# Attention phase rescheduled two steps deep: fourth working buffers, one subtract moved to GpSimd, residual added by accumulating DMA into x1

A Trainium2 kernel in raw Bass for eight cores, reviewed for correctness before it was run.

## The reference

~~~python
import numpy as np
import jax
import jax.numpy as jnp
def _softmax(x, axis=-1):
    return jax.nn.softmax(x, axis=axis)
def _gelu(x):
    return jax.nn.gelu(x, approximate=True)
def _silu(x):
    return jax.nn.silu(x)
def _sigmoid(x):
    return jax.nn.sigmoid(x)
def _layernorm(x, axis=-1, eps=1e-5):
    m = jnp.mean(x, axis=axis, keepdims=True)
    v = jnp.var(x, axis=axis, keepdims=True)
    return (x - m) / jnp.sqrt(v + eps)
def _scatter_add(tgt, idx, src, axis=0):
    return tgt.at[idx].add(src)
def _segment_sum(src, seg, n):
    return jax.ops.segment_sum(src, seg, n)
kernel_name = 'mk_macaron_d1_jaxref_1024_40c268'
def setup_inputs(seed: int = 0):
    np.random.seed(seed)
    _w = jnp.asarray
    def _L0_attn_setup():
        import math
        import jax, jax.numpy as jnp
        import numpy as np
        D = 1024
        B, L = (4, 4096)
        def _linear(x, W, b):
            return jnp.einsum('bld,ed->ble', x, W) + b
        def _ma_k_activation(x, k=0.02):
            x = x / math.sqrt(x.shape[-1])
            return jax.nn.sigmoid(x * k)
        def _ma_q_activation(x):
            x = -x / math.sqrt(x.shape[-1])
            return -jnp.where(x >= 0, x, 0.02 * x)
        key = jax.random.key(seed)
        ks = jax.random.split(key, 9)
        s = 1.0 / math.sqrt(D)
        return {'x': jax.random.normal(ks[0], (B, L, D), dtype=jnp.float32), 'Wq1': jax.random.uniform(ks[1], (D, D), jnp.float32, -s, s), 'bq1': jax.random.uniform(ks[2], (D,), jnp.float32, -s, s), 'Wk1': jax.random.uniform(ks[3], (D, D), jnp.float32, -s, s), 'bk1': jax.random.uniform(ks[4], (D,), jnp.float32, -s, s), 'Wk2': jax.random.uniform(ks[5], (D, D), jnp.float32, -s, s), 'bk2': jax.random.uniform(ks[6], (D,), jnp.float32, -s, s), 'Wproj': jax.random.uniform(ks[7], (D, D), jnp.float32, -s, s), 'bproj': jax.random.uniform(ks[8], (D,), jnp.float32, -s, s)}
    _L0_attn_in = _L0_attn_setup()
    def _L0_ffn_setup():
        import jax, jax.numpy as jnp
        import numpy as np
        HIDDEN = 1024
        INNER = 4096
        def _weight_quant(w):
            scale = 1.0 / jnp.clip(jnp.mean(jnp.abs(w)), 1e-05)
            wq = jnp.clip(jnp.round(w * scale), -1.0, 1.0) / scale
            return w + jax.lax.stop_gradient(wq - w)
        def _act_quant(x):
            scale = 127.0 / jnp.clip(jnp.max(jnp.abs(x), axis=-1, keepdims=True), 1e-05)
            xq = jnp.clip(jnp.round(x * scale), -128.0, 127.0) / scale
            return x + jax.lax.stop_gradient(xq - x)
        def _bitlinear(x, w):
            return jnp.einsum('bsi,oi->bso', _act_quant(x), _weight_quant(w))
        key = jax.random.key(seed)
        k0, k1, k2, k3 = jax.random.split(key, 4)
        x = jax.random.normal(k0, (4, 2048, HIDDEN), dtype=jnp.float32)
        w_gate = jax.random.normal(k1, (INNER, HIDDEN), dtype=jnp.float32) / np.sqrt(HIDDEN)
        w_up = jax.random.normal(k2, (INNER, HIDDEN), dtype=jnp.float32) / np.sqrt(HIDDEN)
        w_down = jax.random.normal(k3, (HIDDEN, INNER), dtype=jnp.float32) / np.sqrt(INNER)
        return {'x': x, 'w_gate': w_gate, 'w_up': w_up, 'w_down': w_down}
    _L0_ffn_in = _L0_ffn_setup()
    _d = {
        "L0_attn_x": _L0_attn_in["x"],
        "L0_attn_Wq1": _L0_attn_in["Wq1"],
        "L0_attn_bq1": _L0_attn_in["bq1"],
        "L0_attn_Wk1": _L0_attn_in["Wk1"],
        "L0_attn_bk1": _L0_attn_in["bk1"],
        "L0_attn_Wk2": _L0_attn_in["Wk2"],
        "L0_attn_bk2": _L0_attn_in["bk2"],
        "L0_attn_Wproj": _L0_attn_in["Wproj"],
        "L0_attn_bproj": _L0_attn_in["bproj"],
        "L0_ffn_w_gate": _L0_ffn_in["w_gate"],
        "L0_ffn_w_up": _L0_ffn_in["w_up"],
        "L0_ffn_w_down": _L0_ffn_in["w_down"],
    }
    _x0 = _d["L0_attn_x"]
    _d["L0_attn_x"] = jax.random.normal(jax.random.fold_in(jax.random.key(seed), 1), (8, 4096, 1024), dtype=_x0.dtype)
    del _x0
    return _d
def reference(L0_attn_x, L0_attn_Wq1, L0_attn_bq1, L0_attn_Wk1, L0_attn_bk1, L0_attn_Wk2, L0_attn_bk2, L0_attn_Wproj, L0_attn_bproj, L0_ffn_w_gate, L0_ffn_w_up, L0_ffn_w_down):
    def _L0_attn_ref(x, Wq1, bq1, Wk1, bk1, Wk2, bk2, Wproj, bproj):
        import math
        import jax, jax.numpy as jnp
        import numpy as np
        D = 1024
        B, L = (4, 4096)
        def _linear(x, W, b):
            return jnp.einsum('bld,ed->ble', x, W) + b
        def _ma_k_activation(x, k=0.02):
            x = x / math.sqrt(x.shape[-1])
            return jax.nn.sigmoid(x * k)
        def _ma_q_activation(x):
            x = -x / math.sqrt(x.shape[-1])
            return -jnp.where(x >= 0, x, 0.02 * x)
        V = x
        K = jnp.exp(_linear(x, Wk1, bk1))
        K_cum = jnp.cumsum(K, axis=1) + 1e-06
        S = jnp.cumsum(K * V, axis=1) / K_cum
        Q = jax.nn.sigmoid(_linear(x, Wq1, bq1))
        O_ar = S * Q
        zero = jnp.zeros_like(x[:, :1, :])
        E = jnp.concatenate([zero, V[:, 1:, :] - O_ar[:, :-1, :]], axis=1)
        qk2_in = jnp.concatenate([zero, x[:, :-1, :]], axis=1)
        K2 = _ma_k_activation(_linear(qk2_in, Wk2, bk2))
        S2 = jnp.cumsum(K2 * E, axis=1)
        Q2 = _ma_q_activation(Q)
        Q2 = jnp.concatenate([zero, Q2[:, :-1, :]], axis=1)
        O_ma = S2 * Q2
        return _linear(O_ar + O_ma, Wproj, bproj)
    def _L0_ffn_ref(x, w_gate, w_up, w_down):
        import jax, jax.numpy as jnp
        import numpy as np
        HIDDEN = 1024
        INNER = 4096
        def _weight_quant(w):
            scale = 1.0 / jnp.clip(jnp.mean(jnp.abs(w)), 1e-05)
            wq = jnp.clip(jnp.round(w * scale), -1.0, 1.0) / scale
            return w + jax.lax.stop_gradient(wq - w)
        def _act_quant(x):
            scale = 127.0 / jnp.clip(jnp.max(jnp.abs(x), axis=-1, keepdims=True), 1e-05)
            xq = jnp.clip(jnp.round(x * scale), -128.0, 127.0) / scale
            return x + jax.lax.stop_gradient(xq - x)
        def _bitlinear(x, w):
            return jnp.einsum('bsi,oi->bso', _act_quant(x), _weight_quant(w))
        gate = jax.nn.silu(_bitlinear(x, w_gate))
        up = _bitlinear(x, w_up)
        return _bitlinear(gate * up, w_down)
    x = L0_attn_x
    x = x + 0.5 * _L0_ffn_ref(_layernorm(x, axis=-1), L0_ffn_w_gate, L0_ffn_w_up, L0_ffn_w_down)
    x = x + _L0_attn_ref(_layernorm(x, axis=-1), L0_attn_Wq1, L0_attn_bq1, L0_attn_Wk1, L0_attn_bk1, L0_attn_Wk2, L0_attn_bk2, L0_attn_Wproj, L0_attn_bproj)
    x = x + 0.5 * _L0_ffn_ref(_layernorm(x, axis=-1), L0_ffn_w_gate, L0_ffn_w_up, L0_ffn_w_down)
    return x
~~~

## The kernel before

This version passed the check below.

Parts that the change does not touch are left out, as marked.

~~~python
import numpy as np
from contextlib import ExitStack
import concourse.bass as bass
import concourse.mybir as mybir
from concourse.bass_utils import run_bass_kernel_spmd
F32 = mybir.dt.float32
I32 = mybir.dt.int32
BF16 = mybir.dt.bfloat16
FP8 = mybir.dt.float8e4
AF = mybir.ActivationFunctionType
ALU = mybir.AluOpType
AXX = mybir.AxisListType.X
MAGIC = 12582912.0
K2SCALE = float(np.float32(0.02)) / 32.0
EPS_LN = 1e-5
EPS_KC = 1e-6
EPS_Q = 1e-5
D = 1024
INNER = 4096
CT = 256
AT = 512
NP = 16
RING = 28
class Sem:
    def __init__(self, st, nc, name):
        self.h = st.enter_context(nc.semaphore(name))
        self.n = 0
class Eng:
# ... lines 29 to 34 left out
    def need(self, *toks):
        top = {}
        for t in toks:
            if t is None:
                continue
            for s, v in (t if isinstance(t, list) else [t]):
                if self.past.get(s, 0) < v and top.get(s, 0) < v:
                    top[s] = v
        todo = list(top.items())
        for s, v in todo:
            self.past[s] = v
        if self.pend is not None:
            self.e.wait_ge(self.pend[0].h, self.pend[1])
            self.pend = None
        if self.attach and todo:
            self.pend = todo.pop()
        for s, v in todo:
            self.e.wait_ge(s.h, v)
    def quiet(self, ins):
        if self.pend is not None:
            ins.wait_op(self.pend[0].h, self.pend[1], "sem-ge")
            self.pend = None
        return ins
# ... lines 58 to 64 left out
def build_nc(L=4096):
    NC = L // CT
    NA = L // AT
    nc = bass.Bass("TRN2", target_bir_lowering=False)
    x_hbm = nc.dram_tensor("x", [L, D], F32, kind="ExternalInput")
    y_hbm = nc.dram_tensor("y", [L, D], F32, kind="ExternalOutput")
    wq1t = nc.dram_tensor("wq1t", [D, D], F32, kind="ExternalInput")
    wk1t = nc.dram_tensor("wk1t", [D, D], F32, kind="ExternalInput")
    wk2t = nc.dram_tensor("wk2t", [D, D], F32, kind="ExternalInput")
    wpt = nc.dram_tensor("wpt", [D, D], F32, kind="ExternalInput")
    wgt = nc.dram_tensor("wgt", [D, INNER], F32, kind="ExternalInput")
    wut = nc.dram_tensor("wut", [D, INNER], F32, kind="ExternalInput")
    wdt = nc.dram_tensor("wdt", [INNER, D], F32, kind="ExternalInput")
    bq1 = nc.dram_tensor("bq1", [D], F32, kind="ExternalInput")
    bk1 = nc.dram_tensor("bk1", [D], F32, kind="ExternalInput")
    bk2 = nc.dram_tensor("bk2", [D], F32, kind="ExternalInput")
    bpr = nc.dram_tensor("bpr", [D], F32, kind="ExternalInput")
    x1_hbm = nc.dram_tensor("x1s", [L, D], F32, kind="Internal")
    x2_hbm = nc.dram_tensor("x2s", [L, D], F32, kind="Internal")
    tern_hbm = [nc.dram_tensor(f"tern{i}", [128, 32768], FP8, kind="Internal") for i in range(3)]
    st = ExitStack()
    sem = lambda n: Sem(st, nc, n)
    PE = Eng(st, nc, nc.tensor, "cT", False)
    V = Eng(st, nc, nc.vector, "cV", True)
    S = Eng(st, nc, nc.scalar, "cS", True)
    G = Eng(st, nc, nc.gpsimd, "cG", False)
    SP = Eng(st, nc, nc.sync, "cY", False)
    te, ve, se, ge, sy = nc.tensor, nc.vector, nc.scalar, nc.gpsimd, nc.sync
    def dma(q, s, out, in_, *toks):
        q.need(*toks)
        q.e.dma_start(out=out, in_=in_).then_inc(s.h, 16)
        s.n += 16
        return (s, s.n)
    BASE = 16512
    KB = 1024
# ... lines 100 to 102 left out
    O_WG, O_WU, O_WD = 0, 32 * KB, 64 * KB
    WG = at("wg8", [128, 8, INNER], FP8, O_WG)
    WU = at("wu8", [128, 8, INNER], FP8, O_WU)
    WD = at("wd8", [128, 32, D], FP8, O_WD)
    O_H = 96 * KB
    ring_base = [12]
    def ring(c, p):
        return (c * NP + p + ring_base[0]) % RING
    hring = at("hring", [128, RING * 2, CT], F32, O_H)
    hs = [hring[:, 2 * i:2 * i + 2, :] for i in range(RING)]
    hq = [hring[:, 2 * i, :].bitcast(BF16).rearrange("p (a b) -> p a b", a=2) for i in range(RING)]
    o = O_H + RING * 2048
    O_XR = o
    xr = [at(f"xr{i}", [128, D], F32, o + i * 4096) for i in range(2)]
# ... lines 117 to 120 left out
    o += 6144
    tq = [at(f"tq{i}", [128, 2, CT], I32, o + i * 2048) for i in range(2)]
    o += 4096
    s2b = [at(f"s2b{i}", [128, CT], F32, o + i * 1024) for i in range(2)]
    o += 2048
    O_KEEP = o
# ... lines 127 to 171 left out
    kcc, kvc, s2c = sm[:, 152:160], sm[:, 160:168], sm[:, 168:176]
    oac, tqc = sm[:, 176:184], sm[:, 184:192]
    rs_tab = sm[:, 192:224]
    nm_tab = sm[:, 224:256]
# ... lines 176 to 178 left out
    ps = st.enter_context(nc.psum_tensor("ps", [128, 8, 512], F32))
    psb = ps[:, :, :].bitcast(BF16)
    bank = lambda b: ps[:, b, :]
    free = [[] for _ in range(8)]
    d_xp = [sem("d_xp0"), sem("d_xp1")]
    xp_free = [None, None]
    slot_off = ([O_WU + i * 8192 for i in range(4)] + [O_WD + i * 8192 for i in range(4)]
                + [O_H + i * 8192 for i in range(7)] + [O_XR])
    slots = [at(f"stg{i}", [128, 2048], F32, a) for i, a in enumerate(slot_off)]
    slot_tok = [None] * 16
    d_slot = [sem(f"d_sl{i}") for i in range(16)]
    srcs = [wgt, wut, wdt]
    dsts = [WG, WU, WD]
    def piece_src(m, j):
        if m < 2:
            ob, icg = divmod(j, 2)
            return bass.AP(srcs[m], icg * 4 * 128 * INNER + ob * 512,
                           [[INNER, 128], [128 * INNER, 4], [1, 512]])
        return bass.AP(srcs[m], j * 2 * 128 * D, [[D, 128], [128 * D, 2], [1, D]])
    def piece_dst(m, j):
        if m < 2:
            ob, icg = divmod(j, 2)
            return dsts[m][:, icg * 4:icg * 4 + 4, ob * 512:(ob + 1) * 512]
        return dsts[m][:, 2 * j:2 * j + 2, :]
    def shaped(ap, m):
        return ap.rearrange("p (a b) -> p a b", a=4 if m < 2 else 2)
    def load_piece(m, j, k):
        return dma(SP, d_slot[k], shaped(slots[k][:, :], m), piece_src(m, j), slot_tok[k])
    gate_tok = [load_piece(0, j, j) for j in range(16)]
    x0_tok = [dma(S, d_xp[t2], xp[t2][:, :], x_hbm.ap()[t2 * 128:(t2 + 1) * 128, :]) for t2 in range(2)]
    iop = at("iop", [128, 128], F32, O_KEEP + 12288)
    iof = at("iof", [128, 128], F32, O_KEEP + 12800)
    G.did(ge.iota(iop[:, :], [[0, 128]], channel_multiplier=1, allow_small_or_imprecise_dtypes=True))
    t_iota = G.did(ge.iota(iof[:, :], [[1, 128]], channel_multiplier=0,
                           allow_small_or_imprecise_dtypes=True))
    V.need(t_iota)
# ... lines 215 to 222 left out
    V.did(ve.memset(sm[:, 152:184], 0.0))
    t_const = V.did(ve.memset(tqc, -1.0))
    d_b = sem("d_b")
    for i, b in enumerate((bq1, bk1, bk2)):
        se.dma_start(out=bsb[:, 8 * i:8 * i + 8], in_=b.ap().rearrange("(j p) -> p j", p=128),
                     allow_slow_non_contiguous=True).then_inc(d_b.h, 16)
        d_b.n += 16
# ... lines 230 to 235 left out
    bh = [at(f"bh{i}", [1, D], BF16, O_KEEP + 18432 + i * 2048) for i in range(3)]
    d_bp = sem("d_bp")
    t = dma(S, d_bp, brow[:, :], bpr.ap()[None, :])
    V.need(t)
    t = V.did(ve.tensor_copy(out=bh[0][:, :], in_=brow[:, :]))
    V.need(t)
    t = V.did(ve.tensor_tensor(out=brem[:, :], in0=brow[:, :], in1=bh[0][:, :], op=ALU.subtract))
    V.need(t)
    t = V.did(ve.tensor_copy(out=bh[1][:, :], in_=brem[:, :]))
    V.need(t)
    t = V.did(ve.tensor_tensor(out=brow[:, :], in0=brem[:, :], in1=bh[1][:, :], op=ALU.subtract))
    V.need(t)
    t_bh = V.did(ve.tensor_copy(out=bh[2][:, :], in_=brow[:, :]))
    t_bp3 = [dma(SP, d_bp, bp3[i:i + 1, :], bh[i][:, :], t_bh) for i in range(3)][-1]
    def newton(var, vv, y, tmp):
        t = V.did(ve.tensor_scalar(out=vv, in0=var, scalar1=EPS_LN, scalar2=None, op0=ALU.add))
        V.need(t)
        t = V.did(ve.tensor_scalar(out=smi[:, 0:2], in0=vv.bitcast(I32), scalar1=1, scalar2=None,
                                   op0=ALU.logical_shift_right))
        V.need(t)
        t = V.did(ve.tensor_scalar(out=y.bitcast(I32), in0=smi[:, 0:2], scalar1=-1.0,
                                   scalar2=float(0x5F3759DF), op0=ALU.mult, op1=ALU.add))
        for _ in range(3):
            V.need(t)
# ... lines 260 to 264 left out
            t = V.did(ve.scalar_tensor_tensor(out=y, in0=tmp, scalar=1.5, in1=y,
                                              op0=ALU.add, op1=ALU.mult))
            yield
        return t
    t_abs = {}
    abs_scr = at("absscr", [128, 2048], BF16, O_XR + 8192)
    abs_free = [None]
    def abs_piece(m, j, k, tok, scr):
        S.need(tok, t_const, abs_free[0] if scr is not None else None)
        t = S.did(se.activation(out=slots[k][:, :] if scr is None else scr[:, :], in_=slots[k][:, :],
                                func=AF.Abs, accum_out=asum[m][:, j:j + 1], saturate=False))
# ... lines 276 to 327 left out
    tab_tok = {}
    def prep(c, src, first_tok, tl=None):
        for t2 in range(0 if tl else 2):
            tl = tl or []
# ... lines 332 to 408 left out
    cu_tok, cg_tok, aq_tok, s2_done = {}, {}, {}, {}
    def ffn_phase(src, dst, first_tok, stats, extra, gate_of, wd_of, enter):
        pp_free = [enter] * 3
        hs_free = [enter] * RING
# ... lines 413 to 421 left out
        def gu(c, p):
# ... lines 423 to 442 left out
            return tg, tu, k
        def two(ap):
            return ap.rearrange("p (a b) -> p a b", a=2)
        def gate_mul(c, p, tg, k):
# ... lines 447 to 529 left out
        def load_resid(c):
            for t2 in range(2):
                r0 = c * CT + t2 * 128
                xr_tok[c, t2] = dma(SP, d_xr[t2], xr[t2][:, :], src.ap()[r0:r0 + 128, :], xr_free[t2],
                                    half_tok.get((15, t2)),
                                    first_tok(2 * c + t2))
        def down(c, t2, pr):
            sl = ring(c, pr)
            if pr == 0:
# ... lines 539 to 585 left out
        for c in range(NC + 1):
# ... lines 587 to 594 left out
            for p in range(NP):
# ... lines 596 to 620 left out
                for _ in range(q_at[p]):
                    nq = next(qg, nq)
                if c < NC:
                    up_mul(c, p, tsl, b, tu, k)
                    prev = (c, p, b)
                    nstep[0] += 1
                if p == 0 and c > 0:
                    t_m = s2_transpose(c - 1, t_m)
                if p == 1:
                    if c > 0:
                        s2_spread(c - 1, t_m)
                    if old is not None:
                        down_evac(*old)
                        old = None
                while evac:
                    t2 = evac.pop(0)
                    if t2 == 1 and c < NC:
                        old = (c - 1, 1)
                    else:
                        down_evac(c - 1, t2)
                for _ in range(prep_at[p]):
                    next(pg, None)
                extra(c, p, 2)
            for _ in pg:
                pass
            while dl:
                t2, pr = dl.pop(0)
                down(c - 1, t2, pr)
                if pr == NP - 1:
                    if t2 == 1 and c < NC:
                        old = (c - 1, 1)
                    else:
                        down_evac(c - 1, t2)
    no_tok = lambda ti: None
    pg0 = prep(0, x_hbm, no_tok, x0_tok)
    for j in range(16):
        abs_piece(0, j, j, gate_tok[j], abs_scr)
        for _ in range((0, 0, 0, 0, 2, 2, 2, 2, 2, 2, 2, 1, 0, 0, 0, 0)[j]):
            next(pg0)
    t_mean[0] = mean_of(0)
    up_slot = {6: 8, 7: 9, 8: 10, 0: 11, 4: 12, 9: 13, 11: 14, 10: 15, 1: 4, 2: 5, 3: 6, 5: 7}
# ... lines 662 to 666 left out
    for j in range(4, 16):
        tern_piece(0, j, j, gate_tok[j])
        if j < 8:
            up_load(j + 8, j, None)
        else:
            up_load(*kept[j - 8], abs_scr)
    for i in range(8, 12):
# ... lines 674 to 678 left out
    def up_clamp(j):
        k = up_slot[j]
        piece_clamp(1, j, k)
        if j in (1, 2, 3, 5):
            n = {1: 12, 2: 13, 3: 14, 5: 15}[j]
            up_slot[n] = k
            up_tok[n] = load_piece(1, n, k)
    piece_scale(1, 0, up_slot[0], up_tok[0], False)
    piece_scale(1, 1, up_slot[1], up_tok[1], True)
    up_clamp(0)
    up_clamp(1)
    piece_scale(1, 2, up_slot[2], up_tok[2], True)
    for _ in pg0:
        pass
    dn_order = list(range(5, 16)) + list(range(5))
    dn_slot = dict(zip(dn_order, [8, 9, 10, 15, 8, 9, 10, 4, 8, 9, 4, 10, 15, 5, 6, 7]))
# ... lines 695 to 698 left out
    def dn_abs(i):
        j = dn_order[i]
        if i < 11:
            abs_piece(2, j, dn_slot[j], dn_tok[j], None)
        else:
            abs_free[0] = qx_free[0]
            abs_piece(2, j, dn_slot[j], dn_tok[j], abs_scr2)
# ... lines 706 to 708 left out
    load_at = {4: [0], 5: [1], 6: [2], 8: [3, 4], 9: [5], 10: [6, 7], 11: [13], 12: [12, 8, 14], 13: [9, 15],
               14: [11, 10]}
    def stage_free(sl):
        k = 8 + sl // 4
        return [t for t in (slot_tok[k], half_tok.get((k, 0)), half_tok.get((k, 1))) if t is not None]
    half = {(16, 0): xp[0], (16, 1): xp[1]}
    for k, off in ((15, O_XR), (10, O_H + 2 * 8192), (6, O_WD + 2 * 8192), (7, O_WD + 3 * 8192)):
        for i in range(2):
            half[k, i] = at(f"half{k}_{i}", [128, D], F32, off + i * 4096)
    d_half = {h: sem(f"d_hf{h[0]}_{h[1]}") for h in half}
    tile_at = dict(zip(range(10, 32), [(k, i) for k in (15, 16, 6, 10, 7, 15, 16, 15, 16, 15, 16) for i in range(2)]))
    tile_tok = {}
    def tile_load(n):
        h = tile_at[n]
        before = half_tok.get(h, xp_free[h[1]] if h[0] == 16 else slot_tok[h[0]])
        tile_tok[n] = dma(SP, d_half[h], half[h][:, :], wdt.ap()[n * 128:(n + 1) * 128, :], before)
    def tile_scale(n, on_act):
        h = tile_at[n]
        half_tok[h] = tern_scale(half[h][:, :], 2, on_act, tile_tok[n])
    def tile_clamp(n):
        h = tile_at[n]
        t = tern_clamp(WD[:, n, :], half[h][:, :], lambda ap: ap, half_tok[h], over(2, n // 2))
        half_tok[h] = t
        if h[0] == 16:
            xp_free[h[1]] = t
        t_tern[2, n // 2] = [t] + (t_tern[2, n // 2] if n % 2 else [])
        later = [i for i in tile_at if i > n and tile_at[i] == h]
        if later:
            tile_load(later[0])
# ... lines 738 to 744 left out
    def start_extra(c, p, k):
        s16 = c * NP + p
        if c < 2 and k == 2:
            for i in abs_at.get(s16, ()):
                dn_abs(i)
            for i in load_at.get(s16, ()):
                dn_load(i)
        if c == 0 and k == 1:
            if p + 3 < 16 and p + 3 < 10:
                piece_scale(1, p + 3, up_slot[p + 3], up_tok[p + 3], True)
            elif p + 2 < 16 and p + 2 >= 10:
                piece_scale(1, p + 2, up_slot[p + 2], up_tok[p + 2], False)
            if p + 2 < 16:
                up_clamp(p + 2)
        if c == 1:
            if p == 0 and k == 2:
                tile_load(12)
                tile_load(13)
            if k == 1:
                if p == 3:
                    t_mean[2] = mean_of(2)
                for j in kept_at.get(p, ()):
                    piece_scale(2, j, dn_slot[j], dn_tok[j], True)
                for n in tiles_at.get(p, ()):
                    tile_scale(n, True)
                for j in kept_at.get(p - 1, ()):
                    kept_clamp(j)
                for n in tiles_at.get(p - 1, ()):
                    tile_clamp(n)
            if p == 11 and k == 0:
                for n in range(24, 32):
                    tile_scale(n, False)
                    tile_clamp(n)
        if k == 2 and (c, p) in ((2, 2), (2, 8), (3, 2)):
            m = len(t_store)
            t_store.append(dma(SP, sem(f"d_t{m}"), tern_hbm[m].ap(), dsts[m][:, :, :].rearrange("p a b -> p (a b)"),
                               sum([t_tern[m, j] for j in range(16)], [])))
        if c == NC - 1 and k == 2:
            if p == 2:
                clear_x.extend([PE.now(), V.now(), S.now()])
# ... lines 785 to 787 left out
            if p == 7:
                w_load(0, PE.now(), t_store[0])
                w_load(1, PE.now(), t_store[1])
        if c == NC and k == 2:
            if p == 0:
                w_load(2, PE.now())
                w_load(3, PE.now())
            if p == 1:
                clear_v.extend([PE.now(), V.now(), S.now()])
                x_col(0)
            if 4 <= p < 12:
                x_turn(0, p - 4)
    def gate_a(c, p):
        return sum([t_tern[m, j] for m in range(2) for j in (p // 2 * 2, p // 2 * 2 + 1)], []) if c == 0 else None
    end_a, clear_x, clear_v = [], [], []
    wg_b = at("wgb", [128, 8, 2 * D], BF16, O_WG)
    wu_b = at("wub", [128, 8, 2 * D], BF16, O_WU)
    wk_t, wk2_t = wg_b[:, :, 0:D], wg_b[:, :, D:2 * D]
    wq_t, wp_t = wu_b[:, :, 0:D], wu_b[:, :, D:2 * D]
    OB = [at(f"ob{i}", [128, 8, AT], BF16, O_WD + i * 8192) for i in range(2)]
    XR = [at(f"xrb{i}", [128, D], F32, O_WD + 16 * KB + i * 4096) for i in range(2)]
    OA = [at(f"oa{i}", [128, AT + 1], F32, O_WD + 24 * KB + i * 2080) for i in range(3)]
    KB_ = [at(f"kb{i}", [128, AT], F32, O_H + i * 2048) for i in range(3)]
    KV = [at(f"kv{i}", [128, AT], F32, O_H + 6144 + i * 2048) for i in range(3)]
    K2 = [at(f"kk{i}", [128, AT], F32, O_H + 12288 + i * 2048) for i in range(3)]
    EB = [at(f"eb{i}", [128, AT], F32, O_H + 18432 + 8224 + i * 2048) for i in range(2)]
    XNT = [at(f"xnt{i}", [128, 8, AT + 1], BF16, a) for i, a in enumerate((O_XR + 8192, O_H + 18432))]
    VB = [at(f"vb{i}", [128, AT], F32, O_H + 32 * KB + i * 2048) for i in range(12)]
    TQ = [at(f"tqa{i}", [128, AT + 1], F32, O_XR + i * 2080) for i in range(3)]
    XT = [at(f"xt{i}", [128, D], F32, O_KEEP + i * 4096) for i in range(4)]
    d_w = [sem(f"d_w{i}") for i in range(4)]
    w_tok = [None] * 4
    def w_load(i, *toks):
        w, src = ((wk_t, wk1t), (wq_t, wq1t), (wk2_t, wk2t), (wp_t, wpt))[i]
        w_tok[i] = dma(G, d_w[i], w, bass.AP(src, 0, [[D, 128], [128 * D, 8], [1, D]]), *toks)
    d_xt = [sem(f"d_xt{i}") for i in range(4)]
    d_res = [sem(f"d_res{i}") for i in range(2)]
    xt_free = [clear_x] * 4
    vb_free = [clear_v] * 12
    xnt_free = [clear_v, end_a]
    kb_free, kv_free, k2_free = [end_a] * 3, [end_a] * 3, [end_a] * 3
    tq_free, oa_free, eb_free = [end_a] * 3, [end_a] * 3, [end_a] * 2
    ob_free = [end_a, end_a]
    xr2_free = [end_a, end_a]
    vb_tok, xnt_tok, xt_tok, ob_tok, xr2_tok = {}, {}, {}, {}, {}
    col_tok = {}
    def x_load(c):
        for t4 in range(4):
            ti = 4 * c + t4
            xt_tok[c, t4] = dma(SP, d_xt[t4], XT[t4][:, :], x1_hbm.ap()[ti * 128:(ti + 1) * 128, :],
                                xt_free[t4], st_tok["x1s", ti])
    def x_norm(c, t4):
        ti = 4 * c + t4
        S.need(xt_tok[c, t4], tab_tok[ti // 2])
        xt_tok[c, t4] = S.did(se.activation(out=XT[t4][:, :], in_=XT[t4][:, :], func=AF.Identity,
                                            scale=rs_tab[:, ti:ti + 1], bias=nm_tab[:, ti:ti + 1]))
    def x_turn(c, dc):
        vi = (c * 8 + dc) % 12
        PE.need(free[6], [xt_tok[c, t4] for t4 in range(4)])
        for t4 in range(4):
            last = te.transpose(out=ps[:, 6, t4 * 128:(t4 + 1) * 128],
                                in_=XT[t4][:, dc * 128:(dc + 1) * 128], identity=ident[:, :])
        t = PE.did(last)
        if dc == 7:
            for t4 in range(4):
                xt_free[t4] = t
        S.need(t, vb_free[vi])
        vb_tok[c, dc] = S.did(se.copy(out=VB[vi][:, :], in_=bank(6)))
        S.need(xnt_free[c % 2], col_tok.get(c))
        t = S.did(se.copy(out=XNT[c % 2][:, dc, 1:AT + 1], in_=bank(6)))
        free[6] = [t]
        xnt_tok[c, dc] = t
    def x_col(c):
        if c == 0:
            G.need(clear_v)
            col_tok[c] = G.did(ge.memset(XNT[0][:, :, 0:1], 0.0))
        else:
            G.need(xnt_free[c % 2], [xnt_tok[c - 1, dc] for dc in range(8)])
            col_tok[c] = G.did(ge.tensor_copy(out=XNT[c % 2][:, :, 0:1],
                                              in_=XNT[(c - 1) % 2][:, :, AT:AT + 1]))
    state = {}
    def project(c, dc):
        s = c * 8 + dc
        b = s % 2
        toks = []
        xt_all = [xnt_tok[c, k] for k in range(8)]
        for wi, (w, off) in enumerate(((wk_t, 1), (wq_t, 1), (wk2_t, 0))):
            PE.need(free[2 * wi + b], w_tok[wi], xt_all, col_tok[c] if wi == 2 else None)
            for kc in range(8):
                last = te.matmul(out=bank(2 * wi + b), lhsT=w[:, kc, dc * 128:(dc + 1) * 128],
                                 rhs=XNT[c % 2][:, kc, off:off + AT], start=(kc == 0), stop=(kc == 7))
            toks.append(PE.did(last))
        if dc == 7:
            xnt_free[c % 2] = toks[2]
        return toks
    def evac_proj(c, dc, toks):
        s = c * 8 + dc
        r, b = s % 3, s % 2
        S.need(toks[0], kb_free[r], t_bias)
        tk = S.did(se.activation(out=KB_[r][:, :], in_=bank(b), func=AF.Exp, bias=bsb[:, 8 + dc:9 + dc]))
        free[b] = [tk]
        G.need(tq_free[r], state.get(("tqc", dc)))
        tc = G.did(ge.tensor_copy(out=TQ[r][:, 0:1], in_=tqc[:, dc:dc + 1]))
        S.need(toks[1], tq_free[r])
        tq_ = S.did(se.activation(out=TQ[r][:, 1:AT + 1], in_=bank(2 + b), func=AF.Tanh, scale=0.5,
                                  bias=bsb[:, dc:dc + 1]))
        free[2 + b] = [tq_]
        G.need(tq_, tc)
        tqn = G.did(ge.tensor_copy(out=tqc[:, dc:dc + 1], in_=TQ[r][:, AT:AT + 1]))
        state["tqc", dc] = tqn
        S.need(toks[2], k2_free[r])
        t2 = S.did(se.activation(out=K2[r][:, :], in_=bank(4 + b), func=AF.Tanh, scale=0.5 * K2SCALE,
                                 bias=bsb[:, 16 + dc:17 + dc]))
        free[4 + b] = [t2]
        state["tq", s] = [tq_, tc, tqn]
        state["k2", s] = t2
        state["k", s] = tk
    def sums(c, dc):
        s = c * 8 + dc
        r = s % 3
        vi = s % 12
        V.need(state["k", s], vb_tok[c, dc], kv_free[r])
        t = V.did(ve.tensor_tensor(out=KV[r][:, :], in0=KB_[r][:, :], in1=VB[vi][:, :], op=ALU.mult))
        yield
        V.need(state.get(("kcc", dc)))
        tk = V.did(ve.tensor_tensor_scan(out=KB_[r][:, :], data0=KB_[r][:, :], data1=KB_[r][:, :],
                                         initial=kcc[:, dc:dc + 1], op0=ALU.add, op1=ALU.bypass))
        G.need(tk)
        tkc = G.did(ge.tensor_copy(out=kcc[:, dc:dc + 1], in_=KB_[r][:, AT - 1:AT]))
        state["kcc", dc] = tkc
        yield
        V.need(t, state.get(("kvc", dc)))
        tv = V.did(ve.tensor_tensor_scan(out=KV[r][:, :], data0=KV[r][:, :], data1=KV[r][:, :],
                                         initial=kvc[:, dc:dc + 1], op0=ALU.add, op1=ALU.bypass))
        G.need(tv)
        tvc = G.did(ge.tensor_copy(out=kvc[:, dc:dc + 1], in_=KV[r][:, AT - 1:AT]))
        state["kvc", dc] = tvc
        state["sums", s] = (tk, tkc, tv, tvc)
        yield
    def recip(c, dc):
        s = c * 8 + dc
        r = s % 3
        tk, tkc, tv, tvc = state["sums", s]
        S.need(tk, tkc)
        t = S.did(se.activation(out=KB_[r][:, :], in_=KB_[r][:, :], func=AF.Ln, scale=2.0, bias=c_2eps))
        S.need(t)
        state["rk", s] = S.did(se.activation(out=KB_[r][:, :], in_=KB_[r][:, :], func=AF.Exp, scale=-1.0))
    def mix(c, dc):
        s = c * 8 + dc
        r, e, vi = s % 3, s % 2, s % 12
        tk, tkc, tv, tvc = state["sums", s]
        V.need(state["rk", s], tv, tvc)
        t = V.did(ve.tensor_tensor(out=KV[r][:, :], in0=KV[r][:, :], in1=KB_[r][:, :], op=ALU.mult))
        kb_free[r] = t
        G.need(oa_free[r], state.get(("oac", dc)))
        toc = G.did(ge.tensor_copy(out=OA[r][:, 0:1], in_=oac[:, dc:dc + 1]))
        yield
        V.need(t, state["tq", s], oa_free[r])
        to = V.did(ve.scalar_tensor_tensor(out=OA[r][:, 1:AT + 1], in0=TQ[r][:, 1:AT + 1], scalar=1.0,
                                           in1=KV[r][:, :], op0=ALU.add, op1=ALU.mult))
        kv_free[r] = [to, tvc]
        G.need(to, toc)
        ton = G.did(ge.tensor_copy(out=oac[:, dc:dc + 1], in_=OA[r][:, AT:AT + 1]))
        state["oac", dc] = ton
        yield
        V.need(to, toc, eb_free[e])
        t = V.did(ve.tensor_tensor(out=EB[e][:, :], in0=VB[vi][:, :], in1=OA[r][:, 0:AT], op=ALU.subtract))
        vb_free[vi] = t
        if c == 0:
            V.need(t)
            t = V.did(ve.memset(EB[e][:, 0:1], 0.0))
        yield
        V.need(t, state["k2", s])
        t = V.did(ve.scalar_tensor_tensor(out=K2[r][:, :], in0=K2[r][:, :], scalar=1.0, in1=EB[e][:, :],
                                          op0=ALU.add, op1=ALU.mult))
        yield
        V.need(t, state.get(("s2c", dc)))
        t = V.did(ve.tensor_tensor_scan(out=K2[r][:, :], data0=K2[r][:, :], data1=K2[r][:, :],
                                        initial=s2c[:, dc:dc + 1], op0=ALU.add, op1=ALU.bypass))
        G.need(t)
        tsc = G.did(ge.tensor_copy(out=s2c[:, dc:dc + 1], in_=K2[r][:, AT - 1:AT]))
        state["s2c", dc] = tsc
        yield
        V.need(t)
        t = V.did(ve.scalar_tensor_tensor(out=EB[e][:, :], in0=TQ[r][:, 0:AT], scalar=1.0, in1=K2[r][:, :],
                                          op0=ALU.add, op1=ALU.mult))
        k2_free[r] = [t, tsc]
        tq_free[r] = [t, state["tq", s][2]]
        yield
        V.need(t, ob_free[c % 2])
        t = V.did(ve.scalar_tensor_tensor(out=OB[c % 2][:, dc, :], in0=EB[e][:, :], scalar=K2SCALE / 4.0,
                                          in1=OA[r][:, 1:AT + 1], op0=ALU.mult, op1=ALU.add))
        eb_free[e] = t
        oa_free[r] = [t, ton]
        ob_tok[c, dc] = t
        yield
    def resid2(c, t4):
        ti = 4 * c + t4
        xr2_tok[c, t4] = dma(SP, d_res[t4 % 2], XR[t4 % 2][:, :], x1_hbm.ap()[ti * 128:(ti + 1) * 128, :],
                             xr2_free[t4 % 2])
    def out_proj(c, u, b):
        t4, hf = divmod(u, 2)
        PE.need(free[b], w_tok[3], t_bp3, t_const, [ob_tok[c, k] for k in range(8)])
        PE.quiet(te.matmul(out=bank(b), lhsT=on3[:, :], rhs=bp3[:, hf * 512:(hf + 1) * 512],
                           start=True, stop=False))
        for kc in range(8):
            last = te.matmul(out=bank(b), lhsT=OB[c % 2][:, kc, t4 * 128:(t4 + 1) * 128],
                             rhs=wp_t[:, kc, hf * 512:(hf + 1) * 512], start=False, stop=(kc == 7))
        t = PE.did(last)
        if u == 7:
            ob_free[c % 2] = t
        return t
    def out_evac(c, u, t, b):
        t4, hf = divmod(u, 2)
        ti = 4 * c + t4
        sl = XR[t4 % 2][:, hf * 512:(hf + 1) * 512]
        V.need(t, xr2_tok[c, t4])
        t = V.did(ve.tensor_tensor(out=sl, in0=bank(b), in1=sl, op=ALU.add))
        free[b] = [t]
        if hf == 1:
            xr2_free[t4 % 2] = dma(SP, d_st[t4 % 2], x2_hbm.ap()[ti * 128:(ti + 1) * 128, :],
                                   XR[t4 % 2][:, :], t)
            st_tok["x2s", ti] = xr2_free[t4 % 2]
    ffn_phase(x_hbm, x1_hbm, no_tok, True, start_extra, gate_a, lambda pr: t_tern[2, pr], abs_free[0])
    end_a += [PE.now(), V.now(), S.now(), G.now(), (d_st[0], d_st[0].n), (d_st[1], d_st[1].n)] + t_store
    d_rw = [sem(f"d_rw{i}") for i in range(7)]
    r_tok = {}
    def t_load(i, k, w, c0, c1, *toks):
        r_tok[k] = dma(SP, d_rw[i], w[:, :, c0:c1],
                       tern_hbm[0 if w is WG else 1].ap().rearrange("p (a b) -> p a b", a=8)[:, :, c0:c1], *toks)
    x2_tok = lambda ti: st_tok["x2s", ti]
    units = []
    pg2 = iter(())
    for s in range(NA * 8 + 1):
        c, dc = divmod(s, 8)
        live = c < NA
        if live:
            if dc == 0 and c + 1 < NA:
                x_load(c + 1)
            if c == NA - 1 and dc == 0:
                dead = [PE.now()]
                xp_free[0] = xp_free[1] = dead
                xd_free[0] = qx_free[0] = aq_free[0] = PE.now()
                pg2 = prep(0, x2_hbm, x2_tok)
            pj = project(c, dc)
            pj_end = PE.now()
        un = None
        if units and s >= units[0][2]:
            un = units.pop(0)
            if un[1] % 2 == 0:
                resid2(un[0], un[1] // 2)
            tw = out_proj(un[0], un[1], 7)
        if c == NA - 1 and dc in (3, 7):
            if dc == 7:
                resid2(c, 0)
            h0 = 0 if dc == 3 else D
            t_load(0 + dc // 4, ("g", dc // 4), WG, h0, h0 + D, pj_end, t_store[0])
            t_load(2 + dc // 4, ("u", dc // 4), WU, h0, h0 + D, pj_end, t_store[1])
        mg, sg = iter(()), iter(())
        if s > 0:
            recip(*divmod(s - 1, 8))
            mg = mix(*divmod(s - 1, 8))
        if live:
            evac_proj(c, dc, pj)
            sg = sums(c, dc)
        next(mg, None)
        next(sg, None)
        next(mg, None)
        next(sg, None)
        next(mg, None)
        if un is not None:
            out_evac(un[0], un[1], tw, 7)
        next(mg, None)
        next(sg, None)
        for _ in mg:
            pass
        if s > 0 and (s - 1) % 8 == 7 and s - 1 < NA * 8 - 1:
            units += [((s - 1) // 8, u, s + 1) for u in range(8)]
        if live and c + 1 < NA:
            if dc < 4:
                x_norm(c + 1, dc)
            if dc == 3:
                x_col(c + 1)
            if dc >= 4:
                x_turn(c + 1, 2 * (dc - 4))
                x_turn(c + 1, 2 * (dc - 4) + 1)
        if c == NA - 1:
            for _ in range((1, 2, 2, 3, 3, 2, 2, 2)[dc]):
                next(pg2, None)
    resid2(NA - 1, 1)
    t_load(4, ("g", 2), WG, 2 * D, 4 * D, pj_end, t_store[0])
    for _ in pg2:
        pass
    end_b = [PE.now(), V.now(), S.now(), G.now(), (d_rw[0], 16), (d_rw[2], 16)]
    ring_base[0] = 20
    late_unit = {}
    def last_units(c, p, k):
        if c > 0 or k != 2 or not 1 <= p <= 4:
            return
        for i in range(2):
            u = 2 * p - 2 + i
            b = (7, 4, 5)[u % 3]
            if u % 2 == 0 and u > 2:
                resid2(NA - 1, u // 2)
            late_unit[u] = out_proj(NA - 1, u, b)
            out_evac(NA - 1, u, late_unit[u], b)
        if p == 4:
            t_load(5, ("u", 2), WU, 2 * D, 4 * D, PE.now(), t_store[1])
            r_tok["d"] = dma(SP, d_rw[6], WD[:, :, :].rearrange("p a b -> p (a b)"), tern_hbm[2].ap(),
                             t_store[2], PE.now(), end_b, [xr2_free[0], xr2_free[1]])
    def gate_c(c, p):
        if c > 0:
            return None
        k = min(p // 4, 2)
        return [r_tok["g", k], r_tok["u", k]]
    ffn_phase(x2_hbm, y_hbm, x2_tok, False, last_units, gate_c, lambda pr: r_tok["d"], end_b)
    for s in d_st:
        sy.wait_ge(s.h, s.n)
    st.close()
    return nc
def kernel(**inp):
    def f32c(a):
        return np.ascontiguousarray(np.asarray(a, dtype=np.float32))
    x = f32c(inp["L0_attn_x"])
    B, L, _ = x.shape
    wT = {
        "wq1t": f32c(np.asarray(inp["L0_attn_Wq1"]).T),
        "wk1t": f32c(np.asarray(inp["L0_attn_Wk1"]).T),
        "wk2t": f32c(np.asarray(inp["L0_attn_Wk2"]).T),
        "wpt": f32c(np.asarray(inp["L0_attn_Wproj"]).T),
        "wgt": f32c(np.asarray(inp["L0_ffn_w_gate"]).T),
# ... lines 1119 to 1131 left out
~~~

## The change

The change deepens the attention pipeline so that `mix` runs two steps behind `project`, which lets `recip` handle two channel blocks at once on odd steps. K, KV, K2 and TQ each get a fourth buffer. The `EB` subtract moves from the Vector engine to GpSimd. The output projection is evacuated by ScalarE and added into `x1_hbm` by an accumulating GpSimd DMA, so the second residual load and the `x2_hbm` tensor go away and the last FFN reads `x1_hbm`.

~~~diff
--- before.py
+++ after.py
@@ -79,9 +79,8 @@
     bk1 = nc.dram_tensor("bk1", [D], F32, kind="ExternalInput")
     bk2 = nc.dram_tensor("bk2", [D], F32, kind="ExternalInput")
     bpr = nc.dram_tensor("bpr", [D], F32, kind="ExternalInput")
     x1_hbm = nc.dram_tensor("x1s", [L, D], F32, kind="Internal")
-    x2_hbm = nc.dram_tensor("x2s", [L, D], F32, kind="Internal")
     tern_hbm = [nc.dram_tensor(f"tern{i}", [128, 32768], FP8, kind="Internal") for i in range(3)]
     st = ExitStack()
     sem = lambda n: Sem(st, nc, n)
     PE = Eng(st, nc, nc.tensor, "cT", False)
@@ -806,31 +805,34 @@
     wq_t, wp_t = wu_b[:, :, 0:D], wu_b[:, :, D:2 * D]
     OB = [at(f"ob{i}", [128, 8, AT], BF16, O_WD + i * 8192) for i in range(2)]
     XR = [at(f"xrb{i}", [128, D], F32, O_WD + 16 * KB + i * 4096) for i in range(2)]
     OA = [at(f"oa{i}", [128, AT + 1], F32, O_WD + 24 * KB + i * 2080) for i in range(3)]
-    KB_ = [at(f"kb{i}", [128, AT], F32, O_H + i * 2048) for i in range(3)]
-    KV = [at(f"kv{i}", [128, AT], F32, O_H + 6144 + i * 2048) for i in range(3)]
-    K2 = [at(f"kk{i}", [128, AT], F32, O_H + 12288 + i * 2048) for i in range(3)]
+    O_4TH = O_XR + 16640
+    KB_ = [at(f"kb{i}", [128, AT], F32, a) for i, a in enumerate([O_H + 2048 * k for k in range(3)] + [O_4TH])]
+    KV = [at(f"kv{i}", [128, AT], F32, a)
+          for i, a in enumerate([O_H + 6144 + 2048 * k for k in range(3)] + [O_4TH + 2048])]
+    K2 = [at(f"kk{i}", [128, AT], F32, a)
+          for i, a in enumerate([O_H + 12288 + 2048 * k for k in range(3)] + [O_4TH + 4096])]
     EB = [at(f"eb{i}", [128, AT], F32, O_H + 18432 + 8224 + i * 2048) for i in range(2)]
-    XNT = [at(f"xnt{i}", [128, 8, AT + 1], BF16, a) for i, a in enumerate((O_XR + 8192, O_H + 18432))]
+    XNT = [at(f"xnt{i}", [128, 8, AT + 1], BF16, a) for i, a in enumerate((O_XR + 8320, O_H + 18432))]
     VB = [at(f"vb{i}", [128, AT], F32, O_H + 32 * KB + i * 2048) for i in range(12)]
-    TQ = [at(f"tqa{i}", [128, AT + 1], F32, O_XR + i * 2080) for i in range(3)]
+    TQ = [at(f"tqa{i}", [128, AT + 1], F32, O_XR + i * 2080) for i in range(4)]
     XT = [at(f"xt{i}", [128, D], F32, O_KEEP + i * 4096) for i in range(4)]
     d_w = [sem(f"d_w{i}") for i in range(4)]
     w_tok = [None] * 4
     def w_load(i, *toks):
         w, src = ((wk_t, wk1t), (wq_t, wq1t), (wk2_t, wk2t), (wp_t, wpt))[i]
         w_tok[i] = dma(G, d_w[i], w, bass.AP(src, 0, [[D, 128], [128 * D, 8], [1, D]]), *toks)
     d_xt = [sem(f"d_xt{i}") for i in range(4)]
-    d_res = [sem(f"d_res{i}") for i in range(2)]
+    d_acc = [sem(f"d_acc{i}") for i in range(2)]
     xt_free = [clear_x] * 4
     vb_free = [clear_v] * 12
     xnt_free = [clear_v, end_a]
-    kb_free, kv_free, k2_free = [end_a] * 3, [end_a] * 3, [end_a] * 3
-    tq_free, oa_free, eb_free = [end_a] * 3, [end_a] * 3, [end_a] * 2
+    kb_free, kv_free, k2_free = [end_a] * 4, [end_a] * 4, [end_a] * 4
+    tq_free, oa_free, eb_free = [end_a] * 4, [end_a] * 3, [end_a] * 2
     ob_free = [end_a, end_a]
     xr2_free = [end_a, end_a]
-    vb_tok, xnt_tok, xt_tok, ob_tok, xr2_tok = {}, {}, {}, {}, {}
+    vb_tok, xnt_tok, xt_tok, ob_tok = {}, {}, {}, {}
     col_tok = {}
     def x_load(c):
         for t4 in range(4):
             ti = 4 * c + t4
@@ -881,9 +883,9 @@
             xnt_free[c % 2] = toks[2]
         return toks
     def evac_proj(c, dc, toks):
         s = c * 8 + dc
-        r, b = s % 3, s % 2
+        r, b = s % 4, s % 2
         S.need(toks[0], kb_free[r], t_bias)
         tk = S.did(se.activation(out=KB_[r][:, :], in_=bank(b), func=AF.Exp, bias=bsb[:, 8 + dc:9 + dc]))
         free[b] = [tk]
         G.need(tq_free[r], state.get(("tqc", dc)))
@@ -891,101 +893,90 @@
         S.need(toks[1], tq_free[r])
         tq_ = S.did(se.activation(out=TQ[r][:, 1:AT + 1], in_=bank(2 + b), func=AF.Tanh, scale=0.5,
                                   bias=bsb[:, dc:dc + 1]))
         free[2 + b] = [tq_]
-        G.need(tq_, tc)
-        tqn = G.did(ge.tensor_copy(out=tqc[:, dc:dc + 1], in_=TQ[r][:, AT:AT + 1]))
-        state["tqc", dc] = tqn
         S.need(toks[2], k2_free[r])
         t2 = S.did(se.activation(out=K2[r][:, :], in_=bank(4 + b), func=AF.Tanh, scale=0.5 * K2SCALE,
                                  bias=bsb[:, 16 + dc:17 + dc]))
         free[4 + b] = [t2]
-        state["tq", s] = [tq_, tc, tqn]
+        state["tq", s] = [tq_, tc]
         state["k2", s] = t2
         state["k", s] = tk
+    def keep_q(c, dc):
+        s = c * 8 + dc
+        G.need(state["tq", s])
+        tqn = G.did(ge.tensor_copy(out=tqc[:, dc:dc + 1], in_=TQ[s % 4][:, AT:AT + 1]))
+        state["tqc", dc] = tqn
+        state["tq", s].append(tqn)
     def sums(c, dc):
         s = c * 8 + dc
-        r = s % 3
+        r = s % 4
         vi = s % 12
         V.need(state["k", s], vb_tok[c, dc], kv_free[r])
         t = V.did(ve.tensor_tensor(out=KV[r][:, :], in0=KB_[r][:, :], in1=VB[vi][:, :], op=ALU.mult))
-        yield
         V.need(state.get(("kcc", dc)))
         tk = V.did(ve.tensor_tensor_scan(out=KB_[r][:, :], data0=KB_[r][:, :], data1=KB_[r][:, :],
                                          initial=kcc[:, dc:dc + 1], op0=ALU.add, op1=ALU.bypass))
         G.need(tk)
         tkc = G.did(ge.tensor_copy(out=kcc[:, dc:dc + 1], in_=KB_[r][:, AT - 1:AT]))
         state["kcc", dc] = tkc
-        yield
         V.need(t, state.get(("kvc", dc)))
         tv = V.did(ve.tensor_tensor_scan(out=KV[r][:, :], data0=KV[r][:, :], data1=KV[r][:, :],
                                          initial=kvc[:, dc:dc + 1], op0=ALU.add, op1=ALU.bypass))
         G.need(tv)
         tvc = G.did(ge.tensor_copy(out=kvc[:, dc:dc + 1], in_=KV[r][:, AT - 1:AT]))
         state["kvc", dc] = tvc
         state["sums", s] = (tk, tkc, tv, tvc)
-        yield
     def recip(c, dc):
         s = c * 8 + dc
-        r = s % 3
+        r = s % 4
         tk, tkc, tv, tvc = state["sums", s]
         S.need(tk, tkc)
         t = S.did(se.activation(out=KB_[r][:, :], in_=KB_[r][:, :], func=AF.Ln, scale=2.0, bias=c_2eps))
         S.need(t)
         state["rk", s] = S.did(se.activation(out=KB_[r][:, :], in_=KB_[r][:, :], func=AF.Exp, scale=-1.0))
     def mix(c, dc):
         s = c * 8 + dc
-        r, e, vi = s % 3, s % 2, s % 12
+        r, q, e, vi = s % 4, s % 3, s % 2, s % 12
         tk, tkc, tv, tvc = state["sums", s]
         V.need(state["rk", s], tv, tvc)
         t = V.did(ve.tensor_tensor(out=KV[r][:, :], in0=KV[r][:, :], in1=KB_[r][:, :], op=ALU.mult))
         kb_free[r] = t
-        G.need(oa_free[r], state.get(("oac", dc)))
-        toc = G.did(ge.tensor_copy(out=OA[r][:, 0:1], in_=oac[:, dc:dc + 1]))
-        yield
-        V.need(t, state["tq", s], oa_free[r])
-        to = V.did(ve.scalar_tensor_tensor(out=OA[r][:, 1:AT + 1], in0=TQ[r][:, 1:AT + 1], scalar=1.0,
+        G.need(oa_free[q], state.get(("oac", dc)))
+        toc = G.did(ge.tensor_copy(out=OA[q][:, 0:1], in_=oac[:, dc:dc + 1]))
+        V.need(t, state["tq", s], oa_free[q])
+        to = V.did(ve.scalar_tensor_tensor(out=OA[q][:, 1:AT + 1], in0=TQ[r][:, 1:AT + 1], scalar=1.0,
                                            in1=KV[r][:, :], op0=ALU.add, op1=ALU.mult))
         kv_free[r] = [to, tvc]
-        G.need(to, toc)
-        ton = G.did(ge.tensor_copy(out=oac[:, dc:dc + 1], in_=OA[r][:, AT:AT + 1]))
-        state["oac", dc] = ton
-        yield
-        V.need(to, toc, eb_free[e])
-        t = V.did(ve.tensor_tensor(out=EB[e][:, :], in0=VB[vi][:, :], in1=OA[r][:, 0:AT], op=ALU.subtract))
+        G.need(to, toc, eb_free[e], vb_tok[c, dc])
+        t = G.did(ge.tensor_tensor(out=EB[e][:, :], in0=VB[vi][:, :], in1=OA[q][:, 0:AT], op=ALU.subtract))
         vb_free[vi] = t
         if c == 0:
-            V.need(t)
-            t = V.did(ve.memset(EB[e][:, 0:1], 0.0))
+            G.need(t)
+            t = G.did(ge.memset(EB[e][:, 0:1], 0.0))
+        ton = G.did(ge.tensor_copy(out=oac[:, dc:dc + 1], in_=OA[q][:, AT:AT + 1]))
+        state["oac", dc] = ton
         yield
         V.need(t, state["k2", s])
         t = V.did(ve.scalar_tensor_tensor(out=K2[r][:, :], in0=K2[r][:, :], scalar=1.0, in1=EB[e][:, :],
                                           op0=ALU.add, op1=ALU.mult))
-        yield
         V.need(t, state.get(("s2c", dc)))
         t = V.did(ve.tensor_tensor_scan(out=K2[r][:, :], data0=K2[r][:, :], data1=K2[r][:, :],
                                         initial=s2c[:, dc:dc + 1], op0=ALU.add, op1=ALU.bypass))
         G.need(t)
         tsc = G.did(ge.tensor_copy(out=s2c[:, dc:dc + 1], in_=K2[r][:, AT - 1:AT]))
         state["s2c", dc] = tsc
-        yield
         V.need(t)
         t = V.did(ve.scalar_tensor_tensor(out=EB[e][:, :], in0=TQ[r][:, 0:AT], scalar=1.0, in1=K2[r][:, :],
                                           op0=ALU.add, op1=ALU.mult))
         k2_free[r] = [t, tsc]
         tq_free[r] = [t, state["tq", s][2]]
-        yield
         V.need(t, ob_free[c % 2])
         t = V.did(ve.scalar_tensor_tensor(out=OB[c % 2][:, dc, :], in0=EB[e][:, :], scalar=K2SCALE / 4.0,
-                                          in1=OA[r][:, 1:AT + 1], op0=ALU.mult, op1=ALU.add))
+                                          in1=OA[q][:, 1:AT + 1], op0=ALU.mult, op1=ALU.add))
         eb_free[e] = t
-        oa_free[r] = [t, ton]
+        oa_free[q] = [t, ton]
         ob_tok[c, dc] = t
-        yield
-    def resid2(c, t4):
-        ti = 4 * c + t4
-        xr2_tok[c, t4] = dma(SP, d_res[t4 % 2], XR[t4 % 2][:, :], x1_hbm.ap()[ti * 128:(ti + 1) * 128, :],
-                             xr2_free[t4 % 2])
     def out_proj(c, u, b):
         t4, hf = divmod(u, 2)
         PE.need(free[b], w_tok[3], t_bp3, t_const, [ob_tok[c, k] for k in range(8)])
         PE.quiet(te.matmul(out=bank(b), lhsT=on3[:, :], rhs=bp3[:, hf * 512:(hf + 1) * 512],
@@ -999,15 +990,17 @@
         return t
     def out_evac(c, u, t, b):
         t4, hf = divmod(u, 2)
         ti = 4 * c + t4
-        sl = XR[t4 % 2][:, hf * 512:(hf + 1) * 512]
-        V.need(t, xr2_tok[c, t4])
-        t = V.did(ve.tensor_tensor(out=sl, in0=bank(b), in1=sl, op=ALU.add))
+        S.need(t, xr2_free[t4 % 2] if hf == 0 else None)
+        t = S.did(se.copy(out=XR[t4 % 2][:, hf * 512:(hf + 1) * 512], in_=bank(b)))
         free[b] = [t]
         if hf == 1:
-            xr2_free[t4 % 2] = dma(SP, d_st[t4 % 2], x2_hbm.ap()[ti * 128:(ti + 1) * 128, :],
-                                   XR[t4 % 2][:, :], t)
+            G.need(t)
+            ge.dma_start(out=x1_hbm.ap()[ti * 128:(ti + 1) * 128, :], in_=XR[t4 % 2][:, :],
+                         accum_op=ALU.add).then_inc(d_acc[t4 % 2].h, 16)
+            d_acc[t4 % 2].n += 16
+            xr2_free[t4 % 2] = (d_acc[t4 % 2], d_acc[t4 % 2].n)
             st_tok["x2s", ti] = xr2_free[t4 % 2]
     ffn_phase(x_hbm, x1_hbm, no_tok, True, start_extra, gate_a, lambda pr: t_tern[2, pr], abs_free[0])
     end_a += [PE.now(), V.now(), S.now(), G.now(), (d_st[0], d_st[0].n), (d_st[1], d_st[1].n)] + t_store
     d_rw = [sem(f"d_rw{i}") for i in range(7)]
@@ -1027,55 +1020,49 @@
             if c == NA - 1 and dc == 0:
                 dead = [PE.now()]
                 xp_free[0] = xp_free[1] = dead
                 xd_free[0] = qx_free[0] = aq_free[0] = PE.now()
-                pg2 = prep(0, x2_hbm, x2_tok)
+                pg2 = prep(0, x1_hbm, x2_tok)
             pj = project(c, dc)
             pj_end = PE.now()
-        un = None
-        if units and s >= units[0][2]:
-            un = units.pop(0)
-            if un[1] % 2 == 0:
-                resid2(un[0], un[1] // 2)
-            tw = out_proj(un[0], un[1], 7)
+        due = []
+        while units and s >= units[0][2] and len(due) < (1 if live else 8):
+            due.append(units.pop(0))
+        if live:
+            evac_proj(c, dc, pj)
+        for un in due:
+            out_evac(*un[:2], out_proj(*un[:2], 7), 7)
         if c == NA - 1 and dc in (3, 7):
-            if dc == 7:
-                resid2(c, 0)
             h0 = 0 if dc == 3 else D
             t_load(0 + dc // 4, ("g", dc // 4), WG, h0, h0 + D, pj_end, t_store[0])
             t_load(2 + dc // 4, ("u", dc // 4), WU, h0, h0 + D, pj_end, t_store[1])
-        mg, sg = iter(()), iter(())
-        if s > 0:
-            recip(*divmod(s - 1, 8))
-            mg = mix(*divmod(s - 1, 8))
-        if live:
-            evac_proj(c, dc, pj)
-            sg = sums(c, dc)
-        next(mg, None)
-        next(sg, None)
-        next(mg, None)
-        next(sg, None)
-        next(mg, None)
-        if un is not None:
-            out_evac(un[0], un[1], tw, 7)
-        next(mg, None)
-        next(sg, None)
-        for _ in mg:
-            pass
-        if s > 0 and (s - 1) % 8 == 7 and s - 1 < NA * 8 - 1:
-            units += [((s - 1) // 8, u, s + 1) for u in range(8)]
+        todo = [m for m in ((s - 2,) if live else (s - 2, s - 1)) if m >= 0]
+        for m in todo:
+            mg = mix(*divmod(m, 8))
+            next(mg)
+            if live:
+                sums(c, dc)
+                keep_q(c, dc)
+            next(mg, None)
+            if m % 8 == 7 and m < NA * 8 - 1:
+                units += [(m // 8, u, s + 1) for u in range(8)]
+        if not todo:
+            sums(c, dc)
+            keep_q(c, dc)
         if live and c + 1 < NA:
             if dc < 4:
                 x_norm(c + 1, dc)
             if dc == 3:
                 x_col(c + 1)
             if dc >= 4:
                 x_turn(c + 1, 2 * (dc - 4))
                 x_turn(c + 1, 2 * (dc - 4) + 1)
+        if live and s % 2:
+            recip(*divmod(s - 1, 8))
+            recip(c, dc)
         if c == NA - 1:
             for _ in range((1, 2, 2, 3, 3, 2, 2, 2)[dc]):
                 next(pg2, None)
-    resid2(NA - 1, 1)
     t_load(4, ("g", 2), WG, 2 * D, 4 * D, pj_end, t_store[0])
     for _ in pg2:
         pass
     end_b = [PE.now(), V.now(), S.now(), G.now(), (d_rw[0], 16), (d_rw[2], 16)]
@@ -1086,10 +1073,8 @@
             return
         for i in range(2):
             u = 2 * p - 2 + i
             b = (7, 4, 5)[u % 3]
-            if u % 2 == 0 and u > 2:
-                resid2(NA - 1, u // 2)
             late_unit[u] = out_proj(NA - 1, u, b)
             out_evac(NA - 1, u, late_unit[u], b)
         if p == 4:
             t_load(5, ("u", 2), WU, 2 * D, 4 * D, PE.now(), t_store[1])
@@ -1099,9 +1084,9 @@
         if c > 0:
             return None
         k = min(p // 4, 2)
         return [r_tok["g", k], r_tok["u", k]]
-    ffn_phase(x2_hbm, y_hbm, x2_tok, False, last_units, gate_c, lambda pr: r_tok["d"], end_b)
+    ffn_phase(x1_hbm, y_hbm, x2_tok, False, last_units, gate_c, lambda pr: r_tok["d"], end_b)
     for s in d_st:
         sy.wait_ge(s.h, s.n)
     st.close()
     return nc
~~~

## The check

The check is the build for the chip, then a run in the instruction-level simulator with its race detector on. The run must end, and the outputs must be finite and agree with the reference within bounds. The ways it can end:

A. it passes
B. a data race: two accesses to the same memory (SBUF, PSUM or DRAM) that nothing orders, a PSUM bank conflict among them
C. a semaphore race: a wait that different increments can meet, or an increment or clear that is not ordered with a wait and can change what the wait sees
D. deadlock or hang: instructions wait on each other for ever, whether the build finds the cycle, the simulator stops, or the run times out
E. NaN or inf turns up in an output or on the way
F. wrong values: finite, but they differ from the reference by more than the check allows
G. a read of memory that was never written or still holds another tile's data, or an access out of bounds
H. the build refuses the kernel: no space, an operand or instruction that the hardware rules do not allow, or a check of the builder such as low-precision accumulation
I. the chip stops the program with an error

## The review, before the run

**Trip order (NA = 8, s = 0..64).**
- `mix(s-2)` needs `state["rk", s-2]`. An even m gets its `recip` at trip m+1 and an odd m at trip m; both come before trip m+2.
- Trip 64 runs mixes 62 and 63, whose `recip` calls ran at trip 63.
- At s = 0 and 1, `todo` is empty and the `if not todo` branch runs `sums` and `keep_q`.
- `sums` has lost all its yields and is now a plain call. `mix` keeps one yield, and two `next` calls finish it.
- `keep_q` appends the third element of `state["tq", s]` at trip s; `mix` reads `[2]` at s+2.
- Every wait names a token from an instruction already emitted, so no wait cycle can form.

**Rotating buffers.**
- KB_, KV, K2 and TQ use `s % 4`. They are released in `mix` at trip s+2 and rewritten at s+4.
- OA uses `q = s % 3` throughout `mix`. Both `toc` and `to` wait on `oa_free[q] = [t, ton]`.
- EB (`s % 2`) is now written by GpSimd after `eb_free[e]`. Its `memset` waits on the subtract, and V waits on the last of these. The Trainium skill's GPSIMD page says consecutive Pool instructions are no barrier between cores; here each dependent pair has a `G.need`.
- VB (12 slots): the closest reuse is d = 7, written at trip 8c+7. Its last user is m = 8c+3, mixed at 8c+5. `vb_free` is now a GpSimd token, which follows `to` and so also the Vector read in `sums`.
- OB: chunk c's units run at trips 8c+10..8c+17. `mix` first rewrites that half at 8c+18, after `ob_free` is set by u = 7. This is tight but correct.
- In `sums`, the multiply reads KB_ and the scan overwrites it with no wait on the multiply. The old s = 0 trip already emitted that pair back to back, and that version passed.

**Accumulating DMA.**
- It is issued from GpSimd, the only queue that may accumulate according to the skill's DMA page.
- The chain is: phase A store, `x_load` on `st_tok["x1s", ti]`, `x_norm` waiting on `xt_tok`, a later `se.copy` on the same engine, `G.need(t)`, then the DMA. The x1 read is therefore finished before the add.
- `d_acc[t4 % 2]` has one DMA in flight, because the hf = 0 copy waits on `xr2_free`.
- `prep` and `load_resid` in the last phase wait on `x2_tok`, which now carries the `d_acc` value. The WD reload waits on both `xr2_free` tokens.
- Chunk 6 has units 6 and 7 left at trip 64. The limit of 8 drains them through bank 7 and `free[7]`. Chunk 7 goes through `last_units` as before.

**Weight overlay.** `pj_end` still follows `project`. The columns reloaded at dc = 3 and dc = 7 are those already consumed.

**Numerics.** The formulas and the fp32 residual add are unchanged.

**Least trusted: the address map.**
- TQ now ends at O_XR+8292 and XNT[0] spans O_XR+8320..16528. The fourth KB_, KV and K2 span O_XR+16640..22784.
- XT starts at `O_KEEP`. The visible increments (6144 + 4096 + 2048) plus 8192 for `xr` give O_XR+20480, so the omitted lines must add at least 2304.
- The alternating "buffer, `o +=`" pattern implies one more buffer before the 6144 block. The 4096-byte `abs_scr` at O_XR+8192 makes 4096 plausible, which puts `O_KEEP` at O_XR+24576. The new blocks then fit with 1792 bytes to spare.
- `prep` for the last phase must not write below `O_KEEP`. The free tokens set for it (`xp`, `xd`, `qx`, `aq`) suggest it does not.
- Entry to TQ and the fourth KB_, KV and K2 is guarded by `end_a`. On exit `hs_free` and `pp_free` start from `end_b`, and the `tq` and `s2b` writes should depend on hidden values produced after it.

Chances: A 79%, B 9%, C 2%, D 2%, E 1%, F 3%, G 1%, H 2%, I 1%.

Forecast: A

## The result

The version passed the check. It also gave the right result on a Trainium2 chip.

## Which parts matter

Each of these was run through the same check:

- the change without its part at lines 942 to 970 (from `G.need(oa_free[r], state.get(("oac", dc)))`) of the kernel before: was refused by the build ("IndexError: list index out of range /   line 1116, in kernel: nc = build_nc(L=L) /   line 1046, in build_nc: next(mg)")

## Why

The pass says that the simulator's race detector found nothing unordered. The code printed shows what orders its riskiest places.

**Producers before consumers.**
- A live trip s runs `mix(s - 2)`. `recip` runs on odd s for s-1 and s, after `sums(c, dc)` of the same trip. So both `state["rk", ...]` entries exist before the two-step-late `mix` reads them.
- Trip 64 mixes 62 and 63, whose reciprocals were emitted at trip 63.
- Each printed wait in the attention loop names an instruction emitted earlier, so those waits cannot form a cycle.

**Four slots and three slots.** KB_, KV, K2 and TQ are held from trip s until `mix` at trip s+2, and they rotate by `s % 4`. OA lives only inside `mix` and stays at three slots, indexed by `q = s % 3`.

The run with old lines 942 to 970 put back tests the OA index. That text says `oa_free[r]`, where r is now `s % 4`. The first m with r = 3 is m = 3, mixed at trip 5, and the three-entry list has no such index. The build stopped with "IndexError: list index out of range" under `next(mg)`. The same old text has five yields, while the new caller advances `mix` only twice, so it would also have stopped part-way; not run, because the index error comes first.

**The subtract on GpSimd.**
- `G.need(to, toc, eb_free[e], vb_tok[c, dc])` covers the Vector write of OA, GpSimd's own write of column 0, the last reader of EB and the ScalarE write of VB.
- On the first chunk `G.need(t)` precedes the memset, and V then waits on that memset.
- Without `toc` there, one Pool instruction would read a column written by an earlier one with no wait on it. Not run.
- All operands of the subtract are in SBUF, so this instruction does not touch PSUM.

**The accumulating DMA into x1.**
- The old x1 rows are read by `x_load`. `x_norm` waits on that load, later ScalarE copies follow it, and `G.need(t)` before the DMA waits on such a copy.
- With `resid2` gone, no later attention read of those rows remains.
- The last FFN waits through `x2_tok`, which now holds the `d_acc` count.
- `d_acc` is indexed by `t4 % 2`, and the hf = 0 copy waits on `xr2_free` before refilling XR. At most one DMA is therefore in flight per semaphore.

**Output projection.** For chunks 0 to 5, chunk c's units run at trips 8c+10 to 8c+17, and OB's half is rewritten first at 8c+18, after `ob_free`. Chunk 6 has two units left at trip 64, and the limit of 8 drains both before phase B ends.

**Addresses.** TQ[3] ends at O_XR+8292, so XNT[0] had to move from O_XR+8192 to O_XR+8320. Left where it was, the two would share 100 bytes (not run). XNT[0] then ends at 16528, below `O_4TH` at 16640, and the fourth buffers end at O_XR+22784.

**What the evidence does not settle.** The value of `O_KEEP` and the places where `prep` writes are in lines left out, so the fit of the fourth buffers rests on the pass and the chip result. The one partial run tests only the agreement of `mix` with the new slot counts. It says nothing of the moved subtract or the accumulating DMA on their own. No timing is shown, so whether the change is faster is open.

## On a chip

A simulator pass by itself leaves open whether the accumulate into HBM and the Pool-to-Pool reads are ordered on silicon; the Trainium skill's pages "DMA: Bandwidth & Descriptors" and "GPSIMD Engine Reference" state that an unordered accumulate can lose a write and that a Pool instruction can read stale bytes from partitions that a different core wrote in the preceding Pool instruction. Here the code waits in both places, and the stated result is that this version was also right on a Trainium2 chip. Nothing shown tells how many chip runs that covers.

## The review in hindsight

The forecast was right. The step that decided it was counting producer and consumer trips: `recip` against `mix(s-2)`, VB reuse at 8c+7 against its mix at 8c+5, and OB reuse at 8c+18 against its last unit at 8c+17. The line "OA uses `q = s % 3` throughout `mix`" is the point that the partial run later confirmed, since the old `oa_free[r]` breaks the build.

The review's least trusted point, the address map, is one that the printed lines do not settle. It worked out from printed sizes that 2304 more bytes were needed and marked the rest as inference.

One statement is looser than its evidence: "The formulas and the fp32 residual add are unchanged." The formula is the same, but the add moved from a Vector `tensor_tensor` to a DMA with `accum_op=ALU.add`. The review cited nothing on that unit's arithmetic. The pass shows the result is within bounds, which is less than unchanged. The review also did not say that the moved subtract's operands are all in SBUF, which GpSimd requires.

## What to carry to other kernels

When a pipeline is deepened and only some of its buffers gain a slot, check every index in the consumer against the length of its own list; here one block left on the old index was refused by the build. When an add moves into an accumulating DMA, list every other reader and writer of the destination bytes and find the semaphore wait between each and the DMA. When work moves to GpSimd, give each Pool instruction that reads or overwrites another Pool instruction's output a wait on it, and keep PSUM operands away from it.
